# A change to a kernel

A Trainium2 kernel in raw Bass. Each change is traced through the code before it is run; then its result is given, and at the end why.

## The inputs

From the reference program:

~~~python
kernel_name = 'mk_gnn_ffn_d1_gnn_r8_481e9d'
~~~

The reference program's inputs, by name, type and shape:

~~~text
x: float32 [12500, 256]
src: int32 [200000]
dst: int32 [200000]
edge_weight: float32 [200000]
L0_gnn_W1: float32 [256, 256]
L0_gnn_b1: float32 [256]
L0_gnn_W2: float32 [256, 256]
L0_gnn_b2: float32 [256]
L0_ffn_W1: float32 [256, 1024]
L0_ffn_b1: float32 [1024]
L0_ffn_Wg: float32 [1024, 8]
L0_ffn_bg: float32 [8]
L0_ffn_Wd: float32 [8, 1024, 256]
L0_ffn_bd: float32 [8, 256]
~~~

## The kernel

This version passes the check below. Parts that the changes do not touch are left out, as marked.

~~~python
import concourse.bass as bass
from concourse import mybir
from contextlib import ExitStack
P = 128
def bass_gnn_then_routed_ffn(
    nc: bass.Bass,
    x: bass.AP,
    src: bass.AP,
    dst: bass.AP,
    edge_weight: bass.AP,
    gnn_W1: bass.AP,
    gnn_b1: bass.AP,
    gnn_W2: bass.AP,
    gnn_b2: bass.AP,
    ffn_W1: bass.AP,
    ffn_b1: bass.AP,
    ffn_Wg: bass.AP,
    ffn_bg: bass.AP,
    ffn_Wd: bass.AP,
    ffn_bd: bass.AP,
    out: bass.AP,
):
    f32, i32 = mybir.dt.float32, mybir.dt.int32
    ALU, ACT, AX = mybir.AluOpType, mybir.ActivationFunctionType, mybir.AxisListType
    N, C = x.shape
    E = dst.shape[0]
    HID = ffn_W1.shape[1]
    NX = ffn_Wg.shape[1]
    KC = C // P
    KH = HID // P
    T = 4
    GE = T * P
    W = 96
    SLOTS = 8
    HALF = SLOTS // 2
    ITERS = -(-E // (GE * SLOTS))
    NG = ITERS * SLOTS
    NH = NG // HALF
    NB = -(-N // P)
    LAST = N - (NB - 1) * P
    NPAD = NB * P
    DEPTH = 5
    AGG = NPAD + W
    GCH = -(-NG // P)
    TBL = NG + 8
    FULL_ROWS = E // GE
    LAST_EDGES = E - FULL_ROWS * GE
    BODY = (GCH - 1) * P
    TAILG = NG - BODY
    NT = NB + NX - 1
    QB = 4
    RING = 2 * QB
    LB = 7
    PAY = HID + C
    FAR = float(NT * P)
    EPS = 1e-5
    PACK = 14
    KWIN = (N - 1) // W
    LNC = NB // T
    LNI = LNC // SLOTS
    LTAIL = NB - LNC * T
    assert SLOTS == 2 * HALF and HALF == 4 and NB < 256 and NPAD < (1 << PACK)
    assert NB % (2 * LB) == 0 and 0 < TAILG <= 32 and FULL_ROWS > BODY
    assert LNC == LNI * SLOTS and LTAIL == 2 and NT % RING == 1 and NH < P
    xn_d = nc.dram_tensor("xn_scratch", [N, C], f32, kind="Internal").ap()
    h1_d = nc.dram_tensor("h1_scratch", [NPAD, C], f32, kind="Internal").ap()
    pay_d = nc.dram_tensor("pay_scratch", [NPAD, PAY], f32, kind="Internal").ap()
    gtab_d = nc.dram_tensor("group_scratch", [2, GCH * P], i32, kind="Internal").ap()
    ctx = ExitStack()
    with ctx:
        def sb(name, shape, dt=f32):
            return ctx.enter_context(nc.sbuf_tensor(name, shape, dt))
        def ps(name, shape):
            return ctx.enter_context(nc.psum_tensor(name, shape, f32))
        def sem(name):
            return ctx.enter_context(nc.semaphore(name))
# ... lines 77 to 82 left out
        S = sb("S", [P, 2, T, W])
        Sov = sb("Sov", [P, T, W])
        cur = sb("cur", [P, T])
        woff = sb("woff", [P, KWIN + 1])
        regs = sb("regs", [1, NH, 4], i32)
        wins = sb("wins", [1, NG, 2], i32)
        wg1 = sb("wg1", [P, KC, C])
        wg2 = sb("wg2", [P, KC, C])
        w1 = sb("w1", [P, KC, HID])
        wgate = sb("wgate", [P, KH, NX])
        b1col = sb("b1col", [P, KH])
        brow = sb("brow", [P, 2 * C + NX])
        zb = sb("zb", [P, C])
        ident = sb("ident", [P, P])
        ones = sb("ones", [P, P])
        before = sb("before", [P, P])
# ... lines 99 to 106 left out
        zneg = sb("zneg", [P, C])
        zexp = sb("zexp", [P, C])
        work = sb("work", [P, 16 * C])
        HT = work[:, 0:HID].rearrange("p (k n) -> p k n", k=KH)
        hid = work[:, HID:2 * HID].rearrange("p (k n) -> p k n", k=KH)
        payh = work[:, 2 * HID:3 * HID]
        w0 = 3 * HID
        xnT = work[:, w0:w0 + C].rearrange("p (k n) -> p k n", k=KC)
        xn2, x1, xb = (work[:, w0 + C * n:w0 + C * (n + 1)] for n in (1, 2, 3))
        helu, hout = payh[:, 0:C], payh[:, C:2 * C]
        eneg = sb("eneg", [P, C])
        esum = sb("esum", [P, C])
        bstat = sb("bstat", [P, 6])
        bmv = sb("bmv", [P, 2])
        bstd = sb("bstd", [P, 2])
        LG = sb("LG", [P, NB + DEPTH, NX])
        epsc = sb("epsc", [P, 1])
        prefer = sb("prefer", [P, NX])
        tnum = sb("tnum", [P, NT])
        iota_p = sb("iota_p", [P, P])
        node = sb("node", [P, NB])
        lists = sb("lists", [P, 2, NT])
# ... lines 129 to 131 left out
        RW = GCH * GE
        def table(n, dt=f32):
            v = flat[:, n * RW:(n + 1) * RW]
            return (v if dt is f32 else v.bitcast(dt)).rearrange("p (c e) -> p c e", c=GCH)
        rdst_i, rsrc_i, rwgt, rdst, rsrc, rrel = table(0, i32), table(1, i32), table(2), table(3), table(4), table(5)
        def gvec(n, dt=f32):
            v = flat[:, 6 * RW + n * GCH:6 * RW + (n + 1) * GCH]
            return v if dt is f32 else v.bitcast(dt)
        def grow(n, dt=f32):
            v = work[0:1, n * GCH * P:(n + 1) * GCH * P]
            return v if dt is f32 else v.bitcast(dt)
        rflat = rows[:, :, :, :].rearrange("p s t c -> p (s t c)")
        def gate(n):
            return rflat[:, n * NB * NX:(n + 1) * NB * NX].rearrange("p (b e) -> p b e", e=NX)
        def per_node(n):
            return rflat[:, 7 * NB * NX + n * NB:7 * NB * NX + (n + 1) * NB]
        wdk = flat[:, 0:NX * KH * C].rearrange("p (k xc) -> p k xc", k=KH)
        o1 = NX * KH * C
        bd = flat[:, o1:o1 + NX * C]
        o2 = o1 + NX * C
        obuf = flat[:, o2:o2 + QB * C].rearrange("p (b c) -> p b c", b=QB)
        payx = flat[:, o2 + QB * C:o2 + QB * C + QB * PAY].rearrange("p (b f) -> p b f", b=QB)
        o3 = o2 + QB * C
        lane_is = flat[:, o3:o3 + 2 * LB * P].rearrange("p (s b n) -> p s b n", s=2, b=LB)
        o4 = o3 + 2 * LB * P
        tile_is = flat[:, o4:o4 + 4 * LB * NT].rearrange("p (s b v n) -> p s b v n", s=2, b=LB, v=2)
        HTx = work[:, 0:2 * HID].rearrange("p (b k n) -> p b k n", b=2, k=KH)
        assert max(o3 + QB * PAY, o4 + 4 * LB * NT) <= KC * AGG and 6 * RW + 8 * GCH <= KC * AGG
        assert 8 * GCH * P <= 16 * C and 7 * NB * NX + 16 * NB <= SLOTS * T * C
        pA = ps("pA", [P, 2, 512])
        pZ = ps("pZ", [P, 512])
        pT = ps("pT", [P, 512])
        pB = ps("pB", [P, 1024])
        pC = ps("pC", [P, 1024])
        pOV = pZ[:, C:C + KC * W]
        pL = pT[:, 0:2 * NT]
        pLG = pA[:, 1, KC * W:KC * W + NX]
        block = ctx.enter_context(nc.Block())
        s_held = {e.engine: sem(f"held_{n}") for n, e in
                  (("sync", nc.sync), ("pool", nc.gpsimd), ("dve", nc.vector), ("act", nc.scalar))}
        s_const = sem("constants_ready")
        NCONST = 10
        s_rows_clear = sem("edge_rows_padded")
        s_rows = sem("edge_rows_loaded")
        s_w = sem("weights_loaded")
        s_tchain = sem("dve_table_step")
        s_float = sem("edge_rows_float")
        s_tT = sem("table_transposed")
# ... lines 180 to 210 left out
        s_elu = [sem(f"elu_ready_{l}") for l in range(2)]
        s_free = [sem(f"elu_store_done_{l}") for l in range(2)]
        s_eln = [sem(f"elu_step_{l}") for l in range(2)]
# ... lines 214 to 220 left out
        s_xT = sem("block_transposed")
        s_xTc = sem("block_transpose_copied")
        s_hT = sem("hidden_ready")
        s_hb = sem("hidden_biased")
        s_gelu = sem("hidden_activated")
        s_log = sem("logits_ready")
        s_lg = sem("logits_copied")
        s_hback = sem("hidden_transposed_back")
        s_payc = sem("hidden_rows_copied")
        s_payst = sem("hidden_rows_stored")
        s_payfree = sem("hidden_rows_store_done")
        s_gate = sem("dve_gate_step")
        s_dlog = sem("logits_less_max_ready")
        s_gexp = sem("gate_exp_ready")
        s_oh = sem("choice_ready")
        s_rank = sem("ranks_ready")
        s_tile = sem("place_matrices_ready")
        s_lmm = sem("list_products_done")
        s_wd = sem("expert_weights_loaded")
        s_et = sem("dve_expert_table_step")
        s_etr = sem("expert_table_ready")
        s_ids = sem("ids_staged")
        s_pg = [sem(f"payload_gathered_{i}") for i in range(QB)]
        s_eT = sem("expert_tile_transposed")
# ... lines 245 to 249 left out
        s_out = [sem(f"output_scattered_{i}") for i in range(QB)]
        def need(eng, semaphore, value):
            if isinstance(value, int) and value < 1:
                return
            eng.wait_ge(semaphore, value)
        def hold(eng, semaphore, value):
            if isinstance(value, int) and value < 1:
                return
            eng.wait_ge(semaphore, value)
            if not isinstance(value, int):
                eng.sem_inc(s_held[eng.engine], 1)
        class Steps:
            def __init__(self, eng, semaphore):
                self.eng, self.sem, self.base, self.n = eng, semaphore, 0, 0
            def then(self, ins, own=False):
                self.n += 1
                ins.then_inc(self.sem, 1)
                (hold if own else need)(self.eng, self.sem, self.base + self.n)
        def within(value, low, high):
            return nc.s_assert_within(value, low, high, skip_runtime_bounds_check_because=
                                      "windows end at the group's largest dst, which is below the number of nodes")
        def runs(eng, count):
            yield 0
            with eng.Fori(1, count - 1) as i:
                yield i
            yield count - 1
        def flows(k, j):
            return not isinstance(j, int) or j - k < NB
        def half_flags(eng, h):
            v = eng.value_load(regs[0:1, bass.ds(h, 1), 0], min_val=0, max_val=(1 << 17) - 1)
            return v >> 16, (v >> 8) & 255, v & 255
        def overflow_windows(eng, g):
            ws = eng.value_load(wins[0:1, bass.ds(g, 1), 0], min_val=0, max_val=NG * P)
            we = eng.value_load(wins[0:1, bass.ds(g, 1), 1], min_val=0, max_val=NG * P)
            return ws, we
        def ticks(eng, start, end, tick):
            with eng.If(start < end):
                with eng.Fori(start, end) as j:
                    tick(nc.s_assert_within(j, 0, NB - 1, skip_runtime_bounds_check_because=
                                            "the table's last end is the number of blocks"))
        @block.sync
        def _(sp):
            def x_chunk(c):
                return x[bass.ds(c * (T * P), T * P), :].rearrange("(t p) f -> p t f", p=P)
            def xn_chunk(c):
                return xn_d[bass.ds(c * (T * P), T * P), :].rearrange("(t p) f -> p t f", p=P)
            AHEAD = SLOTS - 2
# ... lines 297 to 299 left out
            for to, frm in ((rdst_i, dst), (rsrc_i, src), (rwgt, edge_weight)):
                sp.dma_start(to[:, 0:GCH - 1, :],
                             frm[0:BODY * GE].rearrange("(c p e) -> p c e", p=P, e=GE)).then_inc(s_rows, 16)
                sp.dma_start(to[0:FULL_ROWS - BODY, GCH - 1, :],
                             frm[BODY * GE:FULL_ROWS * GE].rearrange("(p e) -> p e", e=GE)).then_inc(s_rows, 16)
                sp.dma_start(to[FULL_ROWS - BODY:FULL_ROWS - BODY + 1, GCH - 1, 0:LAST_EDGES],
                             frm[FULL_ROWS * GE:E].rearrange("(a e) -> a e", a=1)).then_inc(s_rows, 16)
            for c in range(2, AHEAD):
                sp.dma_start(rows[:, c, :, :], x_chunk(c)).then_inc(s_xin[c], 16)
            for i in runs(sp, LNI):
                for s in range(SLOTS):
                    c = SLOTS * i + s
                    to = (s + AHEAD) % SLOTS
                    if not isinstance(i, int) or c + AHEAD <= LNC:
                        need(sp, s_xst[to], 16 * (i + 1 if s >= 2 else i))
                        if isinstance(i, int) and c + AHEAD == LNC:
                            sp.dma_start(rows[:, to, 0, :], x[LNC * T * P:(NB - 1) * P, :]).then_inc(s_xin[to], 16)
                            sp.dma_start(rows[0:LAST, to, 1, :], x[(NB - 1) * P:N, :]).then_inc(s_xin[to], 16)
                        else:
                            sp.dma_start(rows[:, to, :, :], x_chunk(c + AHEAD)).then_inc(s_xin[to], 16)
                    sp.wait_ge(s_nd, c + 1)
                    sp.wait_ge(s_na, c + 1)
                    sp.wait_ge(s_np, c + 1)
                    sp.dma_start(xn_chunk(c), rows[:, s, :, :]).then_inc(s_xst[s], 16)
            sp.wait_ge(s_nd, LNC + 1)
            sp.wait_ge(s_na, LNC + 1)
            sp.dma_start(xn_d[LNC * T * P:(NB - 1) * P, :], rows[:, 0, 0, :]).then_inc(s_xst[0], 16)
            sp.dma_start(xn_d[(NB - 1) * P:N, :], rows[0:LAST, 0, 1, :]).then_inc(s_xst[0], 16)
            for to, frm in ((wg1, gnn_W1), (wg2, gnn_W2), (w1, ffn_W1), (wgate, ffn_Wg)):
                sp.dma_start(to[:, :, :], frm.rearrange("(k p) n -> p k n", p=P)).then_inc(s_w, 16)
            for at, frm in ((0, gnn_b1), (C, gnn_b2), (2 * C, ffn_bg)):
                n = frm.shape[0]
                sp.dma_start(brow[:, at:at + n], frm.rearrange("(a n) -> a n", a=1).to_broadcast([P, n]))\
                  .then_inc(s_w, 16)
            with nc.allow_non_contiguous_dma(reason="1024 bias values, once"):
                sp.dma_start(b1col[:, :], ffn_b1.rearrange("(k p) -> p k", p=P)).then_inc(s_w, 16)
            sp.sem_inc(s_free[0], 1)
            sp.wait_ge(s_elu[0], 2)
            sp.sem_inc(s_free[0], 1)
            with sp.Fori(0, NB) as b:
                sp.wait_ge(s_elu[0], b + 3)
                sp.dma_start(h1_d[bass.ds(b * P, P), :], hout).then_inc(s_h1st, 16)
                sp.wait_ge(s_h1st, 16 * (b + 1))
                sp.sem_inc(s_free[0], 1)
            sp.sem_inc(s_free[1], 1)
            sp.sem_inc(s_payfree, 1)
            sp.wait_ge(s_elu[1], 1)
            sp.dma_start(xb, x[0:P, :]).then_inc(s_xb, 16)
            def blocks_io(j, load=None, x1_rows=True, hidden_rows=True):
                if x1_rows or load is not None:
                    sp.wait_ge(s_elu[1], j + 2)
                if load is not None:
                    load()
                if x1_rows:
                    sp.dma_start(pay_d[bass.ds((j - 1) * P, P), HID:PAY], x1).then_inc(s_x1st, 16)
                    sp.wait_ge(s_x1st, 16 * j)
                sp.sem_inc(s_free[1], 1)
                sp.wait_ge(s_payc, j + 2)
                if hidden_rows:
                    b = j - DEPTH
                    sp.dma_start(pay_d[bass.ds(b * P, P), 0:HID], payh).then_inc(s_payst, 16)
                    sp.wait_ge(s_payst, 16 * (b + 1))
                sp.sem_inc(s_payfree, 1)
            def load_x(j):
                sp.dma_start(xb, x[bass.ds(j * P, P), :]).then_inc(s_xb, 16)
# ... lines 365 to 380 left out
        def _(pool):
# ... lines 382 to 399 left out
            with nc.allow_non_contiguous_dma(reason="512 values each, once"):
                pool.dma_start(gtab_d[0, :].rearrange("(c p) -> p c", p=P), gvec(7, i32)).then_inc(s_gst, 16)
                pool.dma_start(gtab_d[1, :].rearrange("(c p) -> p c", p=P), gvec(4, i32)).then_inc(s_gst, 16)
            pool.wait_ge(s_gst, 32)
            pool.dma_start(grow(0, i32), gtab_d[0:1, :]).then_inc(s_gld, 16)
            pool.dma_start(grow(1, i32), gtab_d[1:2, :]).then_inc(s_gld, 16)
            for i in runs(pool, LNI):
                for s in range(SLOTS):
                    c = SLOTS * i + s
                    hold(pool, s_nmr, c + 1)
                    pool.tensor_scalar(rows[:, s, T - 1, :], rows[:, s, T - 1, :], mv[:, s % 2, T - 1, 0:1],
                                       rstd[:, s % 2, T - 1:T], ALU.subtract, ALU.mult).then_inc(s_np, 1)
                if isinstance(i, int) and i == 0:
                    pool.wait_ge(s_tcopied, 3 * GCH)
# ... lines 414 to 428 left out
                        hold(pool, s_mm[layer], g + 1)
                        for t in range(T):
                            at = idx[:, s // HALF, s % HALF, t:t + 1]
                            pool.indirect_dma_start(rows[:, s, t, :], None, source,
                                                    bass.IndirectOffsetOnAxis(at, 0))\
                                .then_inc(s_gath[layer][s], 16)
            pool.wait_ge(s_payst, 16 * NB)
            pool.wait_ge(s_x1st, 16 * NB)
            def gather(t, q, r):
                hold(pool, s_ids, t + 1)
                pool.indirect_dma_start(payx[:, q, :], None, pay_d,
                                        bass.IndirectOffsetOnAxis(ids[:, r:r + 1], 0)).then_inc(s_pg[q], 16)
            def scatter(t, q, r):
                hold(pool, s_o, t + 3)
                pool.indirect_dma_start(out, bass.IndirectOffsetOnAxis(ids[:, r:r + 1], 0), obuf[:, q, :],
                                        None, bounds_check=N - 1, oob_is_err=False).then_inc(s_out[q], 16)
            for q in range(QB):
                gather(q, q, q)
# ... lines 447 to 454 left out
        def _(act):
            for n in range(3 * GCH):
# ... lines 457 to 459 left out
                act.activation((tdst, tsrc, twgt)[n // GCH][:, :, c * P:c * P + cnt],
                               pB[:, (n % 2) * 512:(n % 2 + 1) * 512].rearrange("p (t g) -> p t g", t=T)[:, :, 0:cnt],
                               ACT.Copy).then_inc(s_tcopied, 1)
            def root(c, par, n):
                act.wait_ge(s_var, c + 1)
                act.activation(std[:, par, 0:n], mv[:, par, 0:n, 1], ACT.Sqrt, bias=epsc[:, :]).then_inc(s_std, 1)
            def normalise(c, slot, par, n):
                act.wait_ge(s_nmr, c + 1)
                for t in range(1, max(n - 1, 2)):
                    last = act.activation(rows[:, slot, t, :], rows[:, slot, t, :], ACT.Identity,
                                          bias=nmr[:, par, t:t + 1], scale=rstd[:, par, t:t + 1])
                last.then_inc(s_na, 1)
# ... lines 472 to 481 left out
            act.wait_ge(s_regs, 1)
            act.wait_ge(s_const, NCONST)
            def stage_block(layer, j, h):
                act.wait_ge(s_add[layer], HALF * (h + 1) + 2)
                hold(act, s_z[layer], j + 1)
                act.activation(stage[:, :, :], aggT[:, :, bass.ds(j * P, P)], ACT.Copy).then_inc(s_stage[layer], 1)
            def exponent(layer, j):
                act.wait_ge(s_zb[layer], j + 2)
                act.wait_ge(s_elu[layer], j + 1)
                act.activation(zneg[:, :], zb[:, :], ACT.Relu, scale=-1.0).then_inc(s_zneg[layer], 1)
                act.wait_ge(s_zneg[layer], j + 1)
                act.activation(zexp[:, :], zneg[:, :], ACT.Exp, scale=-1.0).then_inc(s_zexp[layer], 1)
            def tick1(j, h):
                if flows(0, j):
                    stage_block(0, j, h)
                exponent(0, j)
                if flows(0, j):
                    hold(act, s_stage[0], j + 2)
                    act.activation(aggT[:, :, bass.ds(j * P, P)], zeros[:, :, :], ACT.Copy).then_inc(s_blkclear, 1)
            def tick2(j, h):
                if flows(0, j):
# ... lines 503 to 505 left out
                if flows(2, j):
                    act.wait_ge(s_var2, j + 1)
                    act.wait_ge(s_xn2, j + 1)
                    act.activation(bstd[:, 0:1], bmv[:, 1:2], ACT.Sqrt, bias=epsc[:, :]).then_inc(s_std2, 1)
                act.wait_ge(s_hback, j + 2)
                act.wait_ge(s_payfree, j + 1)
                act.activation(payh, pC[:, :], ACT.Copy).then_inc(s_payc, 1)
                if flows(4, j):
                    act.wait_ge(s_hb, j + 2)
                    act.wait_ge(s_log, j + 2)
                    act.activation(HT, hid, ACT.Gelu).then_inc(s_gelu, 1)
            for sm in (s_stage[0], s_zexp[0], s_stage[1], s_zexp[1], s_std2, s_gelu, s_payc):
                act.sem_inc(sm, 1)
# ... lines 519 to 530 left out
            def copy_half(t, b2):
                act.wait_ge(s_eT, t + 1)
                act.wait_ge(s_y, t + 1)
                act.activation(HTx[:, b2, 0:KH // 2, :],
                               (pB, pC)[b2][:, 0:512].rearrange("p (k n) -> p k n", k=KH // 2),
                               ACT.Copy).then_inc(s_eTa, 1)
            with act.Fori(0, NT // 2) as i:
                for b2 in range(2):
                    copy_half(2 * i + b2, b2)
            copy_half(NT - 1, 0)
        @block.vector
        def _(dve):
            v = nc.vector
            tc = Steps(dve, s_tchain)
            tc.then(v.memset(epsc[:, :], EPS))
            dve.wait_ge(s_rows, 9 * 16)
            parts = ((P, slice(0, GCH - 1)), (TAILG, slice(GCH - 1, GCH)))
            for n, c in parts:
                v.tensor_copy(rsrc[0:n, c, :], rsrc_i[0:n, c, :]).then_inc(s_float, 1)
                tc.then(v.tensor_copy(rdst[0:n, c, :], rdst_i[0:n, c, :]))
            LO, HI, D, Q = gvec(0), gvec(1), gvec(2), gvec(3)
            LOi, Di, Qi, NVi = gvec(4, i32), gvec(5, i32), gvec(6, i32), gvec(7, i32)
# ... lines 553 to 570 left out
            def statistics(c, slot, par, n):
                for t in range(n):
                    last = v.bn_stats(stats[:, par, t, :], rows[:, slot, t, :])
                lnc.then(last, own=True)
                for t in range(n):
                    last = v.bn_aggr(mv[:, par, t, :], stats[:, par, t, :])
                last.then_inc(s_var, 1)
            def scales(c, slot, par, n):
                dve.wait_ge(s_std, c + 1)
                lnc.then(v.reciprocal(rstd[:, par, 0:n], std[:, par, 0:n]))
                v.scalar_tensor_tensor(out=nmr[:, par, 0:n], in0=mv[:, par, 0:n, 0], scalar=-1.0,
                                       in1=rstd[:, par, 0:n], op0=ALU.mult, op1=ALU.mult).then_inc(s_nmr, 1)
                v.tensor_scalar(rows[:, slot, 0, :], rows[:, slot, 0, :], mv[:, par, 0, 0:1], rstd[:, par, 0:1],
                                ALU.subtract, ALU.mult).then_inc(s_nd, 1)
# ... lines 585 to 615 left out
            FL = LOf[:, 0:NH]
# ... lines 617 to 646 left out
            def build_S(layer, g, half):
                dve.wait_ge(s_mm[layer], g + (SLOTS - 1))
                for t in range(T):
                    last = v.tensor_scalar(S[:, half, t, :], iota_w[:, :], tdst[:, t, bass.ds(g, 1)],
                                           twgt[:, t, bass.ds(g, 1)], ALU.is_equal, ALU.mult)
                last.then_inc(s_S[layer], 1)
            def overflow(layer, g, base):
                ws, we = overflow_windows(dve, g)
                with dve.If(ws < we):
                    with dve.Fori(ws, we) as w:
                        k = within(w - ws + 1, 1, KWIN)
                        v.tensor_scalar(cur[:, :], tdst[:, :, bass.ds(g, 1)].rearrange("p t g -> p (t g)"),
                                        woff[:, bass.ds(k, 1)], None, ALU.subtract).then_inc(s_ovc[layer], 1)
                        dve.wait_ge(s_ovc[layer], w + 1)
                        for t in range(T):
# ... lines 662 to 670 left out
            def edges_half(layer, h, half, bases, with_overflow):
                for u in range(HALF):
                    g = HALF * h + u
                    build_S(layer, g + 1, (u + 1) % 2)
                    hold(dve, s_add[layer], g + 2)
                    if with_overflow:
                        overflow(layer, g, bases[u])
                    dve.wait_ge(s_mm[layer], g + 1 + SLOTS)
                    to = aggT[:, :, bass.ds(bases[u], W)]
                    v.tensor_tensor(to, to, pA[:, u % 2, 0:KC * W].rearrange("p (k n) -> p k n", k=KC), ALU.add)\
                     .then_inc(s_add[layer], 1)
            def stage_idx(layer, h, half):
                v.tensor_copy(idx[:, half, :, :], tsrc[:, :, bass.ds(h * HALF, HALF)].rearrange("p t g -> p g t"))\
                 .then_inc(s_idx[layer], 1)
            def z_biased(layer, j):
                dve.wait_ge(s_z[layer], j + 1)
                dve.wait_ge(s_zexp[layer], j + 1)
                dve.wait_ge(s_elu[layer], j + 1)
                v.tensor_tensor(zb[:, :], pZ[:, 0:C], brow[:, layer * C:(layer + 1) * C], ALU.add)\
                 .then_inc(s_zb[layer], 1)
            def elu(layer, j, to):
                dve.wait_ge(s_zexp[layer], j + 2)
                v.tensor_scalar(eneg[:, :], zexp[:, :], -1.0, None, ALU.add).then_inc(s_eln[layer], 1)
                if layer == 0:
                    dve.wait_ge(s_free[0], j + 1)
                dve.wait_ge(s_eln[layer], j + 1)
                return v.scalar_tensor_tensor(out=to, in0=zb[:, :], scalar=0.0, in1=eneg[:, :],
                                              op0=ALU.max, op1=ALU.add)
            def tick1(j):
                z_biased(0, j)
                elu(0, j, hout).then_inc(s_elu[0], 1)
            bc = Steps(dve, s_tick)
            def tick2(j):
# ... lines 704 to 706 left out
                if flows(3, j):
                    dve.wait_ge(s_xT, j + 1)
                    dve.wait_ge(s_hT, j + 1)
                    v.tensor_copy(xnT, pT[:, 0:C].rearrange("p (k n) -> p k n", k=KC)).then_inc(s_xTc, 1)
                if flows(4, j):
                    dve.wait_ge(s_hT, j + 1)
                    dve.wait_ge(s_gelu, j + 1)
                    v.tensor_tensor(hid, pB[:, :].rearrange("p (k n) -> p k n", k=KH),
                                    b1col[:, :].unsqueeze(2).to_broadcast([P, KH, P]), ALU.add).then_inc(s_hb, 1)
                if flows(1, j):
                    bc.then(elu(1, j, esum[:, :]))
                if flows(2, j):
                    dve.wait_ge(s_std2, j + 2)
                    bc.then(v.reciprocal(bstd[:, 1:2], bstd[:, 0:1]))
                    dve.wait_ge(s_xT, j + 1)
                    v.tensor_scalar(xn2, x1, bmv[:, 0:1], bstd[:, 1:2], ALU.subtract, ALU.mult).then_inc(s_xn2, 1)
                if flows(1, j):
                    dve.wait_ge(s_xb, 16 * (j + 1))
                    dve.wait_ge(s_free[1], j + 1)
                    dve.wait_ge(s_xn2, j + 2)
                    v.tensor_tensor(x1, esum[:, :], xb, ALU.add).then_inc(s_elu[1], 1)
                    dve.wait_ge(s_elu[1], j + 2)
                    bc.then(v.bn_stats(bstat[:, :], x1), own=True)
                    v.bn_aggr(bmv[:, :], bstat[:, :]).then_inc(s_var2, 1)
                dve.wait_ge(s_log, j + 2)
                v.tensor_tensor(LG[:, bass.ds(j, 1), :].rearrange("p b e -> p (b e)"), pLG,
                                brow[:, 2 * C:2 * C + NX], ALU.add).then_inc(s_lg, 1)
            for layer in range(2):
                if layer:
                    dve.wait_ge(s_blkclear, NB)
                    dve.wait_ge(s_w, 8 * 16)
                    for s in range(SLOTS):
                        dve.wait_ge(s_gath[0][s], 16 * T * ITERS)
# ... lines 740 to 764 left out
            gc = Steps(dve, s_gate)
            dve.wait_ge(s_lg, NB + DEPTH + 1)
            dve.wait_ge(s_mm[1], NG + SLOTS)
            lg = LG[:, DEPTH:DEPTH + NB, :]
            DL, EX, SC, OH, CNT, INC, PL = (gate(n) for n in range(7))
            MX, EM, SM, RS, GATE, SMX, VAL, AT, FARV, PLACE, TIL, LAN, NUM = (per_node(n) for n in range(13))
            PLi, TLi = (per_node(n).bitcast(i32) for n in (13, 14))
            def wide(a):
                return a.unsqueeze(2).to_broadcast([P, NB, NX])
            def across(a):
                return a.unsqueeze(1).to_broadcast([P, NB, NX])
# ... lines 776 to 784 left out
            gc.then(v.tensor_tensor(SC, SC, wide(SMX), ALU.is_equal))
            v.tensor_tensor(OH, SC, wide(VAL), ALU.mult).then_inc(s_oh, 1)
            gc.then(v.tensor_reduce(SM, EX, axis=AX.X, op=ALU.add))
            gc.then(v.reciprocal(RS, SM))
            gc.then(v.tensor_tensor(GATE, EM, RS, ALU.mult))
            dve.wait_ge(s_rank, 1)
            HB = NB // 2
            for n in range(2):
                gc.then(v.tensor_copy(CNT[:, n * HB:(n + 1) * HB, :],
                                      pC[:, n * 512:n * 512 + HB * NX].rearrange("p (b e) -> p b e", e=NX)))
            for e in range(NX):
                last = v.tensor_tensor_scan(INC[:, :, e], CNT[:, :, e], CNT[:, :, e], 0.0, ALU.add, ALU.bypass)
            gc.then(last)
            gc.then(v.tensor_tensor(PL, INC, CNT, ALU.subtract))
            n_e, tiles, ends, starts, first = (eneg[:, 8 * n:8 * n + NX] for n in range(5))
            ti, tj = (eneg[:, 8 * n:8 * n + NX].bitcast(i32) for n in (5, 6))
            assert NX == 8
            gc.then(v.tensor_scalar(n_e, INC[:, NB - 1, :], float(P - 1), None, ALU.add))
            gc.then(v.tensor_copy(ti, n_e))
            gc.then(v.tensor_scalar(tj, ti, 7, None, ALU.arith_shift_right))
            gc.then(v.tensor_copy(tiles, tj))
            gc.then(v.tensor_tensor_scan(ends, tiles, tiles, 0.0, ALU.add, ALU.bypass))
# ... lines 807 to 818 left out
            gc.then(v.tensor_copy(TIL, TLi))
            gc.then(v.scalar_tensor_tensor(out=LAN, in0=TIL, scalar=-float(P), in1=PLACE,
                                           op0=ALU.mult, op1=ALU.add))
            gc.then(v.tensor_scalar(NUM, node[:, :], -float(N), None, ALU.add))
            for i in runs(dve, NB // (2 * LB)):
                for n in range(2):
                    need(dve, s_lmm, 2 * i + n - 1)
                    v.tensor_tensor(lane_is[:, n, :, :],
                                    iota_p[:, :].unsqueeze(1).to_broadcast([P, LB, P]),
                                    LAN[:, bass.ds((2 * i + n) * LB, LB)].unsqueeze(2).to_broadcast([P, LB, P]),
                                    ALU.is_equal)
                    for k in range(LB):
                        b = (2 * i + n) * LB + k
                        for u, value in ((0, NUM), (1, GATE)):
                            last = v.tensor_scalar(tile_is[:, n, k, u, :], tnum[:, :], TIL[:, bass.ds(b, 1)],
                                                   value[:, bass.ds(b, 1)], ALU.is_equal, ALU.mult)
                    last.then_inc(s_tile, 1)
            et = Steps(dve, s_et)
            starts = starts[0:1, :]
            ex, tmp = work[0:1, 0:NT], work[0:1, C:C + NT]
            et.then(v.memset(ex, 0.0))
            for e in range(1, NX):
                et.then(v.tensor_scalar(tmp, tnum[0:1, :], starts[:, e:e + 1], None, ALU.is_ge))
                et.then(v.tensor_tensor(ex, ex, tmp, ALU.add))
            v.tensor_scalar(etab[0:1, :], ex, float(C), None, ALU.mult).then_inc(s_etr, 1)
            dve.wait_ge(s_lmm, NB // LB)
            et.then(v.tensor_scalar(lists[:, 0, :], pL[:, 0:NT], float(N), None, ALU.add))
            et.then(v.tensor_copy(lists[:, 1, :], pL[:, NT:2 * NT]))
            def stage_ids(t, r):
                v.tensor_copy(ids[:, r:r + 1], lists[:, 0, bass.ds(t, 1)]).then_inc(s_ids, 1)
            for q in range(QB):
                stage_ids(q, q)
            dve.wait_ge(s_wd, 16 * (KH + 1))
            dve.wait_ge(s_etr, 1)
            def copy_half(t, b2):
                dve.wait_ge(s_eT, t + 1)
                v.tensor_copy(HTx[:, b2, KH // 2:KH, :],
                              (pB, pC)[b2][:, 512:1024].rearrange("p (k n) -> p k n", k=KH // 2)).then_inc(s_eTd, 1)
            def output(t, q):
                ec = dve.value_load(etab[0:1, bass.ds(t, 1)], min_val=0, max_val=(NX - 1) * C)
                dve.wait_ge(s_y, t + 3)
                v.tensor_tensor(obuf[:, q, :], pA[:, q % 2, 0:C], bd[:, bass.ds(ec, C)], ALU.add).then_inc(s_yb, 1)
                dve.wait_ge(s_yb, t + 1)
                v.scalar_tensor_tensor(out=obuf[:, q, :], in0=obuf[:, q, :], scalar=lists[:, 1, bass.ds(t, 1)],
                                       in1=payx[:, q, HID:PAY], op0=ALU.mult, op1=ALU.add).then_inc(s_o, 1)
            copy_half(0, 0)
            for i in runs(dve, NT // RING):
# ... lines 866 to 875 left out
        def _(pe):
# ... lines 877 to 892 left out
            pe.wait_ge(s_regs, 1)
            pe.wait_ge(s_const, NCONST)
            for sm in (s_xT, s_hT, s_z[0], s_z[1], s_log, s_hback):
                pe.sem_inc(sm, 1)
            pe.sem_inc(s_y, 2)
            def products(slot, Sx, to, semaphore):
                for k in range(KC):
                    for t in range(T):
                        last = mm(to[:, k * W:(k + 1) * W], rows[:, slot, t, k * P:(k + 1) * P], Sx[:, t, :],
                                  start=(t == 0), stop=(t == T - 1))
                last.then_inc(semaphore, 1)
            def z_part(layer, j):
                wg = (wg1, wg2)[layer]
                pe.wait_ge(s_stage[layer], j + 2)
                pe.wait_ge(s_zb[layer], j + 2)
                for k in range(KC):
                    last = mm(pZ[:, 0:C], stage[:, k, :], wg[:, k, :], start=(k == 0), stop=(k == KC - 1))
                last.then_inc(s_z[layer], 1)
            def tick1(j):
                z_part(0, j)
            def tick2(j):
                if flows(4, j - 1):
                    pe.wait_ge(s_gelu, j + 1)
                pe.wait_ge(s_payc, j + 1)
                for m in range(KH):
                    last = nc.tensor.transpose(pC[:, m * P:(m + 1) * P], HT[:, m, :], ident[:, :])
                last.then_inc(s_hback, 1)
                if flows(3, j):
                    pe.wait_ge(s_xTc, j + 2)
                pe.wait_ge(s_lg, j + 1)
                for m in range(KH):
                    last = mm(pLG, HT[:, m, :], wgate[:, m, :], start=(m == 0), stop=(m == KH - 1))
                last.then_inc(s_log, 1)
                if flows(3, j):
                    pe.wait_ge(s_hb, j + 2)
                    for m in range(KH):
                        for k in range(KC):
                            last = mm(pB[:, m * P:(m + 1) * P], w1[:, k, m * P:(m + 1) * P], xnT[:, k, :],
                                      start=(k == 0), stop=(k == KC - 1))
                    last.then_inc(s_hT, 1)
                if flows(0, j):
                    z_part(1, j)
                if flows(2, j):
                    pe.wait_ge(s_xn2, j + 2)
                    for k in range(KC):
                        last = nc.tensor.transpose(pT[:, k * P:(k + 1) * P], xn2[:, k * P:(k + 1) * P], ident[:, :])
                    last.then_inc(s_xT, 1)
            def edges_half(layer, i, h, half, with_overflow):
                for u in range(HALF):
                    s, g = half * HALF + u, HALF * h + u
                    pe.wait_ge(s_gath[layer][s], 16 * T * (i + 1))
# ... lines 944 to 966 left out
            pe.wait_ge(s_oh, 1)
            pe.wait_ge(s_payc, NB + DEPTH + 1)
            pe.wait_ge(s_hb, NB + 5)
            HB = NB // 2
# ... lines 971 to 973 left out
                              gate(3)[:, n * HB:(n + 1) * HB, :].rearrange("p b e -> p (b e)"), start=True, stop=True)
            last.then_inc(s_rank, 1)
            pe.wait_ge(s_xTc, NB + 3)
            for i in runs(pe, NB // (2 * LB)):
                for n in range(2):
                    pe.wait_ge(s_tile, 2 * i + n + 1)
                    for k in range(LB):
                        outer = isinstance(i, int)
                        last = mm(pL, lane_is[:, n, k, :], tile_is[:, n, k, :, :].rearrange("p v n -> p (v n)"),
                                  start=(outer and i == 0 and n == 0 and k == 0),
                                  stop=(outer and i > 0 and n == 1 and k == LB - 1))
                    last.then_inc(s_lmm, 1)
            pe.wait_ge(s_wd, 16 * (KH + 1))
            pe.wait_ge(s_etr, 1)
            def transpose_tile(i, q):
                pe.wait_ge(s_pg[q], 16 * (i + 1))
                for m in range(KH):
                    last = nc.tensor.transpose((pB, pC)[q % 2][:, m * P:(m + 1) * P],
                                               payx[:, q, m * P:(m + 1) * P], ident[:, :])
                last.then_inc(s_eT, 1)
            def expert(t, q):
                ec = pe.value_load(etab[0:1, bass.ds(t, 1)], min_val=0, max_val=(NX - 1) * C)
                pe.wait_ge(s_o, t + 1)
                pe.wait_ge(s_eTa, t + 1)
                pe.wait_ge(s_eTd, t + 1)
                for m in range(KH):
                    last = mm(pA[:, q % 2, 0:C], HTx[:, q % 2, m, :], wdk[:, m, bass.ds(ec, C)],
                              start=(m == 0), stop=(m == KH - 1))
                last.then_inc(s_y, 1)
# ... lines 1003 to 1008 left out
_INS = ['x', 'src', 'dst', 'edge_weight', 'L0_gnn_W1', 'L0_gnn_b1', 'L0_gnn_W2', 'L0_gnn_b2',
        'L0_ffn_W1', 'L0_ffn_b1', 'L0_ffn_Wg', 'L0_ffn_bg', 'L0_ffn_Wd', 'L0_ffn_bd']
def kernel(**inputs):
# ... lines 1012 to 1017 left out
    for name in _INS:
        a = _np.ascontiguousarray(inputs[name])
        arrays[f"in_{name}_dram"] = a
        args.append(nc.dram_tensor(f"in_{name}_dram", a.shape, _mybir.dt.from_np(a.dtype), kind="ExternalInput").ap())
    args.append(nc.dram_tensor("out_0_dram", inputs['x'].shape, _mybir.dt.float32, kind="ExternalOutput").ap())
# ... lines 1023 to 1027 left out
~~~

## The check

Each version is built for the chip and then run in the instruction-level simulator with its race detector on. The run must end, and the outputs must be finite and agree with the reference within bounds. A version can fail by a data race, a semaphore race, a deadlock, NaN or inf, wrong values, a read of memory that it has not written, or a refusal by the build. The simulator fills memory that was never written with NaN and refuses most reads of bytes that still belong to an earlier tile.

## Change 1, to the kernel above

~~~diff
--- before.py
+++ after.py
@@ -53,6 +53,9 @@
     LB = 7
     PAY = HID + C
     FAR = float(NT * P)
+    PG = P + NX
+    PERB = 512 // PG
+    FUSED = 2 * PERB
     EPS = 1e-5
     PACK = 14
     KWIN = (N - 1) // W
@@ -60,7 +63,7 @@
     LNI = LNC // SLOTS
     LTAIL = NB - LNC * T
     assert SLOTS == 2 * HALF and HALF == 4 and NB < 256 and NPAD < (1 << PACK)
-    assert NB % (2 * LB) == 0 and 0 < TAILG <= 32 and FULL_ROWS > BODY
+    assert NB % (2 * LB) == 0 and C + (KH - FUSED) * P <= 512 and 0 < TAILG <= 32 and FULL_ROWS > BODY
     assert LNC == LNI * SLOTS and LTAIL == 2 and NT % RING == 1 and NH < P
     xn_d = nc.dram_tensor("xn_scratch", [N, C], f32, kind="Internal").ap()
     h1_d = nc.dram_tensor("h1_scratch", [NPAD, C], f32, kind="Internal").ap()
@@ -89,7 +92,7 @@
         wg1 = sb("wg1", [P, KC, C])
         wg2 = sb("wg2", [P, KC, C])
         w1 = sb("w1", [P, KC, HID])
-        wgate = sb("wgate", [P, KH, NX])
+        identg = sb("identg", [P, KH, PG])
         b1col = sb("b1col", [P, KH])
         brow = sb("brow", [P, 2 * C + NX])
         zb = sb("zb", [P, C])
@@ -114,11 +117,10 @@
         xnT = work[:, w0:w0 + C].rearrange("p (k n) -> p k n", k=KC)
         xn2, x1, xb = (work[:, w0 + C * n:w0 + C * (n + 1)] for n in (1, 2, 3))
         helu, hout = payh[:, 0:C], payh[:, C:2 * C]
-        eneg = sb("eneg", [P, C])
-        esum = sb("esum", [P, C])
         bstat = sb("bstat", [P, 6])
         bmv = sb("bmv", [P, 2])
         bstd = sb("bstd", [P, 2])
+        lgpart = sb("lgpart", [P, 2, NX])
         LG = sb("LG", [P, NB + DEPTH, NX])
         epsc = sb("epsc", [P, 1])
         prefer = sb("prefer", [P, NX])
@@ -154,6 +156,7 @@
         o3 = o2 + QB * C
         lane_is = flat[:, o3:o3 + 2 * LB * P].rearrange("p (s b n) -> p s b n", s=2, b=LB)
         o4 = o3 + 2 * LB * P
+        in_tile = work[:, 0:2 * LB * NT].rearrange("p (s b n) -> p s b n", s=2, b=LB)
         tile_is = flat[:, o4:o4 + 4 * LB * NT].rearrange("p (s b v n) -> p s b v n", s=2, b=LB, v=2)
         HTx = work[:, 0:2 * HID].rearrange("p (b k n) -> p b k n", b=2, k=KH)
         assert max(o3 + QB * PAY, o4 + 4 * LB * NT) <= KC * AGG and 6 * RW + 8 * GCH <= KC * AGG
@@ -165,12 +168,13 @@
         pC = ps("pC", [P, 1024])
         pOV = pZ[:, C:C + KC * W]
         pL = pT[:, 0:2 * NT]
+        pF = pC[:, :].rearrange("p (b n) -> p b n", b=2)[:, :, 0:PERB * PG].rearrange("p b (c g) -> p b c g", g=PG)
         pLG = pA[:, 1, KC * W:KC * W + NX]
         block = ctx.enter_context(nc.Block())
         s_held = {e.engine: sem(f"held_{n}") for n, e in
                   (("sync", nc.sync), ("pool", nc.gpsimd), ("dve", nc.vector), ("act", nc.scalar))}
         s_const = sem("constants_ready")
-        NCONST = 10
+        NCONST = 11
         s_rows_clear = sem("edge_rows_padded")
         s_rows = sem("edge_rows_loaded")
         s_w = sem("weights_loaded")
@@ -224,6 +228,7 @@
         s_hb = sem("hidden_biased")
         s_gelu = sem("hidden_activated")
         s_log = sem("logits_ready")
+        s_lgp = sem("logits_parts_ready")
         s_lg = sem("logits_copied")
         s_hback = sem("hidden_transposed_back")
         s_payc = sem("hidden_rows_copied")
@@ -234,7 +239,9 @@
         s_gexp = sem("gate_exp_ready")
         s_oh = sem("choice_ready")
         s_rank = sem("ranks_ready")
+        s_in = sem("in_tile_ready")
         s_tile = sem("place_matrices_ready")
+        s_tgate = sem("gate_matrices_ready")
         s_lmm = sem("list_products_done")
         s_wd = sem("expert_weights_loaded")
         s_et = sem("dve_expert_table_step")
@@ -325,7 +332,8 @@
             sp.wait_ge(s_na, LNC + 1)
             sp.dma_start(xn_d[LNC * T * P:(NB - 1) * P, :], rows[:, 0, 0, :]).then_inc(s_xst[0], 16)
             sp.dma_start(xn_d[(NB - 1) * P:N, :], rows[0:LAST, 0, 1, :]).then_inc(s_xst[0], 16)
-            for to, frm in ((wg1, gnn_W1), (wg2, gnn_W2), (w1, ffn_W1), (wgate, ffn_Wg)):
+            for to, frm in ((wg1, gnn_W1), (wg2, gnn_W2), (w1, ffn_W1),
+                            (identg[:, :, P:PG], ffn_Wg)):
                 sp.dma_start(to[:, :, :], frm.rearrange("(k p) n -> p k n", p=P)).then_inc(s_w, 16)
             for at, frm in ((0, gnn_b1), (C, gnn_b2), (2 * C, ffn_bg)):
                 n = frm.shape[0]
@@ -432,6 +440,14 @@
                             pool.indirect_dma_start(rows[:, s, t, :], None, source,
                                                     bass.IndirectOffsetOnAxis(at, 0))\
                                 .then_inc(s_gath[layer][s], 16)
+            for i in runs(pool, NB // (2 * LB)):
+                for n in range(2):
+                    c = 2 * i + n
+                    hold(pool, s_lmm, c - 1)
+                    hold(pool, s_in, c + 1)
+                    pool.tensor_tensor(tile_is[:, n, :, 1, :], in_tile[:, n, :, :],
+                                       per_node(4)[:, bass.ds(c * LB, LB)].unsqueeze(2).to_broadcast([P, LB, NT]),
+                                       ALU.mult).then_inc(s_tgate, 1)
             pool.wait_ge(s_payst, 16 * NB)
             pool.wait_ge(s_x1st, 16 * NB)
             def gather(t, q, r):
@@ -509,7 +525,9 @@
                     act.activation(bstd[:, 0:1], bmv[:, 1:2], ACT.Sqrt, bias=epsc[:, :]).then_inc(s_std2, 1)
                 act.wait_ge(s_hback, j + 2)
                 act.wait_ge(s_payfree, j + 1)
-                act.activation(payh, pC[:, :], ACT.Copy).then_inc(s_payc, 1)
+                act.activation(payh[:, 0:FUSED * P].rearrange("p (b c n) -> p b c n", b=2, n=P), pF[:, :, :, 0:P],
+                               ACT.Copy)
+                act.activation(payh[:, FUSED * P:], pT[:, C:C + (KH - FUSED) * P], ACT.Copy).then_inc(s_payc, 1)
                 if flows(4, j):
                     act.wait_ge(s_hb, j + 2)
                     act.wait_ge(s_log, j + 2)
@@ -543,6 +561,8 @@
             v = nc.vector
             tc = Steps(dve, s_tchain)
             tc.then(v.memset(epsc[:, :], EPS))
+            dve.wait_ge(s_const, 3)
+            v.tensor_copy(identg[:, :, 0:P], ident[:, :].unsqueeze(1).to_broadcast([P, KH, P])).then_inc(s_const, 1)
             dve.wait_ge(s_rows, 9 * 16)
             parts = ((P, slice(0, GCH - 1)), (TAILG, slice(GCH - 1, GCH)))
             for n, c in parts:
@@ -690,11 +710,11 @@
                  .then_inc(s_zb[layer], 1)
             def elu(layer, j, to):
                 dve.wait_ge(s_zexp[layer], j + 2)
-                v.tensor_scalar(eneg[:, :], zexp[:, :], -1.0, None, ALU.add).then_inc(s_eln[layer], 1)
+                v.tensor_scalar(zexp[:, :], zexp[:, :], -1.0, None, ALU.add).then_inc(s_eln[layer], 1)
                 if layer == 0:
                     dve.wait_ge(s_free[0], j + 1)
                 dve.wait_ge(s_eln[layer], j + 1)
-                return v.scalar_tensor_tensor(out=to, in0=zb[:, :], scalar=0.0, in1=eneg[:, :],
+                return v.scalar_tensor_tensor(out=to, in0=zb[:, :], scalar=0.0, in1=zexp[:, :],
                                               op0=ALU.max, op1=ALU.add)
             def tick1(j):
                 z_biased(0, j)
@@ -714,7 +734,7 @@
                     v.tensor_tensor(hid, pB[:, :].rearrange("p (k n) -> p k n", k=KH),
                                     b1col[:, :].unsqueeze(2).to_broadcast([P, KH, P]), ALU.add).then_inc(s_hb, 1)
                 if flows(1, j):
-                    bc.then(elu(1, j, esum[:, :]))
+                    bc.then(elu(1, j, zb[:, :]))
                 if flows(2, j):
                     dve.wait_ge(s_std2, j + 2)
                     bc.then(v.reciprocal(bstd[:, 1:2], bstd[:, 0:1]))
@@ -724,13 +744,18 @@
                     dve.wait_ge(s_xb, 16 * (j + 1))
                     dve.wait_ge(s_free[1], j + 1)
                     dve.wait_ge(s_xn2, j + 2)
-                    v.tensor_tensor(x1, esum[:, :], xb, ALU.add).then_inc(s_elu[1], 1)
+                    v.tensor_tensor(x1, zb[:, :], xb, ALU.add).then_inc(s_elu[1], 1)
                     dve.wait_ge(s_elu[1], j + 2)
                     bc.then(v.bn_stats(bstat[:, :], x1), own=True)
                     v.bn_aggr(bmv[:, :], bstat[:, :]).then_inc(s_var2, 1)
-                dve.wait_ge(s_log, j + 2)
-                v.tensor_tensor(LG[:, bass.ds(j, 1), :].rearrange("p b e -> p (b e)"), pLG,
-                                brow[:, 2 * C:2 * C + NX], ALU.add).then_inc(s_lg, 1)
+                dve.wait_ge(s_payc, j + 2)
+                hold(dve, s_log, j + 2)
+                v.tensor_reduce(lgpart[:, 0, :], pF[:, :, :, P:PG].rearrange("p b c e -> p e b c"),
+                                axis=AX.XY, op=ALU.add)
+                v.tensor_tensor(lgpart[:, 1, :], pLG, brow[:, 2 * C:2 * C + NX], ALU.add).then_inc(s_lgp, 1)
+                dve.wait_ge(s_lgp, j + 1)
+                v.tensor_tensor(LG[:, bass.ds(j, 1), :].rearrange("p b e -> p (b e)"), lgpart[:, 0, :],
+                                lgpart[:, 1, :], ALU.add).then_inc(s_lg, 1)
             for layer in range(2):
                 if layer:
                     dve.wait_ge(s_blkclear, NB)
@@ -796,8 +821,8 @@
                 last = v.tensor_tensor_scan(INC[:, :, e], CNT[:, :, e], CNT[:, :, e], 0.0, ALU.add, ALU.bypass)
             gc.then(last)
             gc.then(v.tensor_tensor(PL, INC, CNT, ALU.subtract))
-            n_e, tiles, ends, starts, first = (eneg[:, 8 * n:8 * n + NX] for n in range(5))
-            ti, tj = (eneg[:, 8 * n:8 * n + NX].bitcast(i32) for n in (5, 6))
+            n_e, tiles, ends, starts, first = (zexp[:, 8 * n:8 * n + NX] for n in range(5))
+            ti, tj = (zexp[:, 8 * n:8 * n + NX].bitcast(i32) for n in (5, 6))
             assert NX == 8
             gc.then(v.tensor_scalar(n_e, INC[:, NB - 1, :], float(P - 1), None, ALU.add))
             gc.then(v.tensor_copy(ti, n_e))
@@ -822,17 +847,18 @@
             gc.then(v.tensor_scalar(NUM, node[:, :], -float(N), None, ALU.add))
             for i in runs(dve, NB // (2 * LB)):
                 for n in range(2):
-                    need(dve, s_lmm, 2 * i + n - 1)
-                    v.tensor_tensor(lane_is[:, n, :, :],
-                                    iota_p[:, :].unsqueeze(1).to_broadcast([P, LB, P]),
-                                    LAN[:, bass.ds((2 * i + n) * LB, LB)].unsqueeze(2).to_broadcast([P, LB, P]),
-                                    ALU.is_equal)
-                    for k in range(LB):
-                        b = (2 * i + n) * LB + k
-                        for u, value in ((0, NUM), (1, GATE)):
-                            last = v.tensor_scalar(tile_is[:, n, k, u, :], tnum[:, :], TIL[:, bass.ds(b, 1)],
-                                                   value[:, bass.ds(b, 1)], ALU.is_equal, ALU.mult)
-                    last.then_inc(s_tile, 1)
+                    c = 2 * i + n
+                    need(dve, s_lmm, c - 1)
+                    need(dve, s_tgate, c - 1)
+                    def blocks(a, width):
+                        return a[:, bass.ds(c * LB, LB)].unsqueeze(2).to_broadcast([P, LB, width])
+                    v.tensor_tensor(in_tile[:, n, :, :], tnum[:, :].unsqueeze(1).to_broadcast([P, LB, NT]),
+                                    blocks(TIL, NT), ALU.is_equal).then_inc(s_in, 1)
+                    v.tensor_tensor(lane_is[:, n, :, :], iota_p[:, :].unsqueeze(1).to_broadcast([P, LB, P]),
+                                    blocks(LAN, P), ALU.is_equal)
+                    hold(dve, s_in, c + 1)
+                    v.tensor_tensor(tile_is[:, n, :, 0, :], in_tile[:, n, :, :], blocks(NUM, NT), ALU.mult)\
+                     .then_inc(s_tile, 1)
             et = Steps(dve, s_et)
             starts = starts[0:1, :]
             ex, tmp = work[0:1, 0:NT], work[0:1, C:C + NT]
@@ -914,14 +940,17 @@
                 if flows(4, j - 1):
                     pe.wait_ge(s_gelu, j + 1)
                 pe.wait_ge(s_payc, j + 1)
-                for m in range(KH):
-                    last = nc.tensor.transpose(pC[:, m * P:(m + 1) * P], HT[:, m, :], ident[:, :])
-                last.then_inc(s_hback, 1)
+                pe.wait_ge(s_lg, j + 1)
+                for m in range(FUSED):
+                    mm(pF[:, m // PERB, m % PERB, :], HT[:, m, :], identg[:, m, :], start=True, stop=True)
                 if flows(3, j):
                     pe.wait_ge(s_xTc, j + 2)
-                pe.wait_ge(s_lg, j + 1)
-                for m in range(KH):
-                    last = mm(pLG, HT[:, m, :], wgate[:, m, :], start=(m == 0), stop=(m == KH - 1))
+                for m in range(FUSED, KH):
+                    at = C + (m - FUSED) * P
+                    last = nc.tensor.transpose(pT[:, at:at + P], HT[:, m, :], ident[:, :])
+                last.then_inc(s_hback, 1)
+                for m in range(FUSED, KH):
+                    last = mm(pLG, HT[:, m, :], identg[:, m, P:PG], start=(m == FUSED), stop=(m == KH - 1))
                 last.then_inc(s_log, 1)
                 if flows(3, j):
                     pe.wait_ge(s_hb, j + 2)
@@ -934,6 +963,7 @@
                     z_part(1, j)
                 if flows(2, j):
                     pe.wait_ge(s_xn2, j + 2)
+                    pe.wait_ge(s_payc, j + 2)
                     for k in range(KC):
                         last = nc.tensor.transpose(pT[:, k * P:(k + 1) * P], xn2[:, k * P:(k + 1) * P], ident[:, :])
                     last.then_inc(s_xT, 1)
@@ -977,6 +1007,7 @@
             for i in runs(pe, NB // (2 * LB)):
                 for n in range(2):
                     pe.wait_ge(s_tile, 2 * i + n + 1)
+                    pe.wait_ge(s_tgate, 2 * i + n + 1)
                     for k in range(LB):
                         outer = isinstance(i, int)
                         last = mm(pL, lane_is[:, n, k, :], tile_is[:, n, k, :, :].rearrange("p v n -> p (v n)"),
~~~

### Trace

1. The diff in order.
 - Constants PG, PERB, FUSED and one assert.
 - `wgate` becomes `identg` [P, KH, PG]. `eneg` and `esum` are dropped, `lgpart` is added.
 - `in_tile` is a view of `work`, `pF` a view of `pC`.
 - NCONST goes from 10 to 11; semaphores `s_lgp`, `s_in`, `s_tgate` are added.
 - SP loads the gate weights into `identg[:, :, P:PG]`.
 - Pool gains a loop writing `tile_is[:, n, :, 1, :]`.
 - ACT copies `payh` from `pF` and `pT`.
 - DVE fills `identg`, does ELU in place in `zexp`/`zb`, reduces logits from `pF`, and has a new place-matrix loop.
 - PE does fused products, transposes into `pT`, and takes extra waits.

2. Sizes. The 1024 bias values and `pB` 1024 wide give HID=1024, KH=8. `pOV` inside 512 columns fits C=256, KC=2. NX=8, so PG=136, PERB=3, FUSED=6, and C + 2·128 = 512 passes the assert. NB%14==0, LTAIL==2 with LNC a multiple of 8, and NT%8==1 fit NB=98, NT=105. `pF` uses 408 of 512 columns in each bank, so no product crosses a bank. SBUF growth: 4352−1024·2−256+64 = 2112 bytes; no total can be formed from the printed lines.

3. Fused product. `mm(pF[:, m // PERB, m % PERB, :], HT[:, m, :], identg[:, m, :], start=True, stop=True)` gives HT.T beside the partial logits for m=0..5. Three products share a bank, each with start. The Trainium skill's PSUM page says such a start clears bits, not data, and none of these accumulates later. m=6,7 accumulate in `pLG` with start at m==6. The reduce sums six parts, and `lgpart[:, 1]` adds `pLG` and bias. The values agree with the old sum. Each DVE instruction here has at most one PSUM tensor input, which is legal.

4. Does `pC` see two engines at once? At tick j PE writes after `s_payc` j+1 and `s_lg` j+1, so ACT and DVE have finished tick j−1. ACT reads after `s_hback` j+2; DVE reads after `s_payc` j+2 and `s_log` j+2. For j=0 the values are 1, 1, 2, 2, 2 with the base of 1. PE, ACT and DVE take turns.

5. And bank `pT`? PE transposes m=6,7 after `s_xTc` j+2, so DVE's `xnT` copy is over. ACT reads after `s_hback`. PE's xn2 transposes wait for `pe.wait_ge(s_payc, j + 2)`, and DVE copies again only after `s_xT`. At j=101 (NB+3) the `s_xTc` wait is skipped, but DVE's last copy was at j=100 and was waited for there. `pL` starts after `s_payc` NB+DEPTH+1. Ordered throughout.

6. Could the new DVE wait on `s_payc` close a cycle? ACT's copy needs `s_hback` (PE at tick j needs ticks j−1 and DVE's early `xnT` copy) and `s_payfree` j+1 (SP after tick j−1). None needs DVE's logit step of tick j. ACT's gelu follows on `s_hb` and `s_log`, both produced without it. No cycle in the printed lines; the left-out lines of tick2 are not judged.

7. In-place ELU. ACT rewrites `zexp` for j+1 only after `s_elu` j+2, which comes after DVE's read of `zexp`. In layer 1 `zb` is overwritten after `s_zexp` j+2, when ACT's Relu has read it. `z_biased` of j+1 waits `s_elu[1]` j+2, after `x1` was formed. The read-after-write on `zexp` waits `s_eln`. The later table views in `zexp` start after ACT's last exponent was consumed by DVE.

8. `identg`. SP writes columns 128..135 and DVE writes 0..127, so the bytes are disjoint. `dve.wait_ge(s_const, 3)` relies on the first three increments covering `ident`; the producers (lines 382 to 399) are left out, so this stays open. PE waits NCONST, now 11, matching the added increment.

9. New place-matrix loop: NB//(2·LB)=7 trips, chunks c=0..13. DVE writes `in_tile[:, n]` after `s_lmm` c−1 and `s_tgate` c−1. For c=2 that means tgate ≥1, so Pool has finished chunk 0 in slot 0. For c=7, tgate ≥6, so chunk 5 in slot 1 is done. Pool reads after `hold(pool, s_in, c + 1)`. GATE is `per_node(4)`, the fifth name in its list, written before `s_in`. Pool's output `tile_is[.., 1, .]` waits `s_lmm` c−1, and PE waits both `s_tile` and `s_tgate`. Within the loop the slots are closed. Pool touches SBUF only.

10. Who uses `in_tile`'s bytes before and after? It is `work[:, 0:1470]`: slot 0 is columns 0..734, slot 1 is 735..1469. Before: HT and hid, last used by PE and ACT before the final `s_lg`; fine. `payh` begins at column 2048, so SP's store is clear of it. After: `ex, tmp = work[0:1, 0:NT], work[0:1, C:C + NT]`, that is partition 0, columns 0..104 and 256..360, both inside slot 0.

11. Is Pool's last read of slot 0 over when DVE writes `ex`? That read is chunk c=12, which raises `s_tgate` to 13. DVE's last waits in the loop, at c=13, are `s_lmm` ≥12, `s_tgate` ≥12 and its own `s_in` ≥14. Twelve covers Pool chunks 0..11 only. Right after comes `et.then(v.memset(ex, 0.0))`, then the `tmp` writes.

12. Might another edge cover it? The `et` steps wait only for DVE itself. `s_lmm` ≥12 covers PE chunks 0..11, and PE's wait on tgate 13 belongs to chunk 12. `dve.wait_ge(s_lmm, NB // LB)` asks for 14 and would cover Pool, but it stands after the memset, the tmp loop and the `etab` write. So `tensor_tensor(tile_is[:, 0, :, 1, :], in_tile[:, 0, :, :], ...)` for c=12 reads partition 0, columns 0..104, with nothing ordering it before DVE's memset. The old loop kept no intermediate in `work`, so these early `ex` writes met no Pool reader. The hazard is new.

13. Weighing. PSUM sharing, ELU reuse and the logit sum close. The wait `s_const` ≥3 is only an unseen possibility. The Pool read of slot 0 against the DVE writes of `ex` and `tmp` lacks an edge on every schedule, even if timing usually lets Pool finish first. A race detector that goes by ordering should report it, so the forecast is a data race on `work`.

Verdict before the run: it fails with a data race (chance of passing: 13 in 100).

### Result

The version failed with a data race.

~~~text
RaceCondition: Single-core race (core 0)
WRITE(work) without proper synchronization with prior op READ(work) which is Pool instruction #3200, but this WRITE is only synchronized with Pool instructions through #3199.
Prior Instruction I-815 :  PL TensorTensor wait:S[in_tile_ready]>=13 out=[dt.float32@aggT_set+21353:[[25280, 128], [210, 7], [1, 105]]] in=[dt.float32@work_set:[[4096, 128], [1, 735]], dt.float32@rows_set+5964:[[8192, 128], [1, 7], [0, 105]]] op=AluOpType.mult  update:S[gate_matrices_ready]++1
Current Instruction I-5631 : DVE Memset out=[dt.float32@work_set:[[4096, 1], [1, 105]]] mode=Const constant=0  update:S[dve_expert_table_step]++1
~~~

## Trying a fix

Steps 11 and 12 found it: Pool #3200 is chunk 12 (`in_tile_ready` >= 13), reading `work`; the DVE memset I-5631 is ordered only through #3199, count 12. DVE must wait for all NB // LB gate products before `ex` and `tmp` are written.

~~~diff
--- before.py
+++ after.py
@@ -861,4 +861,5 @@
                      .then_inc(s_tile, 1)
             et = Steps(dve, s_et)
+            dve.wait_ge(s_tgate, NB // LB)
             starts = starts[0:1, :]
             ex, tmp = work[0:1, 0:NT], work[0:1, C:C + NT]
~~~

Fourteen increments of `s_tgate` cover both last Pool chunks, so every Pool read of `in_tile` precedes the memset and the `tmp` writes. Pool's last chunks need only `s_lmm` up to 12 and `s_in` up to 14, all raised without the code after the wait, so no cycle forms. Later HTx copies come behind PE's own wait on `s_tgate`. The remaining risk is a second fault touching left-out lines, which this early stop could have hidden. Chance of passing: 87 in 100.

The patched version passed the check.

The pass confirms the missing order. The patch cures the fault and keeps the whole change; it was not run on a chip. "DVE must wait for all NB // LB gate products" is too strong: `ex` and `tmp` share bytes with slot 0 alone, so chunk 13's read of slot 1 does not conflict. A wait for 13 would order chunk 12's read, the one that conflicts; the order after chunk 13 is more than the fault asks for. The printed lines show no second place to mend.

## Why change 1 failed

The rule, from the check's message: a write needs a synchronised order after an earlier read of the same bytes by another engine. A wait that frees a slot for reuse covers its earlier user, not its last one.

The old kernel had the same `ex` line but no `in_tile` in `work` and no Pool loop that reads it. On a chip the Trainium skill's architecture page calls unsynchronised concurrent access a real hazard: a late Pool read could take zeros in partition 0 and spoil gate weights (not run).

The trace in hindsight. The forecast of a data race on `work` was right. Steps 11 and 12 decided it and hold.

Step 9 holds too: at c=7 the wait of 6 covers chunks 0 to 5, so chunk 5, the earlier user of slot 1, is done. It speaks of reuse within the loop and leaves the bytes' next user to step 10.

Step 8 left `s_const` >= 3 open on unprinted producers. The patched version leaves that wait alone and passed, so the doubt is settled for the simulator. Step 6 set aside the left-out lines of tick2; the pass showed no deadlock there.

To carry over. When a change parks an intermediate for another engine in a shared work buffer, check the last trip: a slot-reuse wait of c-1 leaves the final readers uncovered for whatever next writes those bytes.
